# A change to a kernel

A Trainium2 kernel in Tile. Each change is traced through the code before it is run; then its result is given, and at the end why.

## The kernel

This version passes the check below.

~~~python
from contextlib import ExitStack
import concourse.bass as bass
import concourse.tile as tile
from concourse import mybir
from concourse.bass import ts
from concourse.masks import make_identity
from concourse._compat import with_exitstack
F32 = mybir.dt.float32
AF = mybir.ActivationFunctionType
ALU = mybir.AluOpType
AX = mybir.AxisListType
PSUM = bass.MemoryType.PSUM
DRAM = bass.MemoryType.DRAM
P = 128
EPS = 1e-5
GW = 512
TG = GW // P
A11, A12, A22, S1, S2, S3, S4 = range(7)
DONE = (0, 3, 2, 1)
class Pump:
    def __init__(self):
        self.jobs = []
        self.rate = 1
        self.gate = None
        self.owed = 0
    def add(self, gen):
        self.jobs.append(gen)
    def mark(self):
        self.gate = self.jobs[-1] if self.jobs else None
    def pass_mark(self):
        while self.gate in self.jobs:
            self.step(1)
    def step(self, n=1):
        self.owed += n
        n, self.owed = int(self.owed), self.owed - int(self.owed)
        while n > 0 and self.jobs:
            try:
                next(self.jobs[0])
                n -= 1
            except StopIteration:
                self.jobs.pop(0)
    def drain(self):
        while self.jobs:
            self.step(1)
@with_exitstack
def kernel_body(
    ctx: ExitStack,
    tc: tile.TileContext,
    x: bass.AP,
    xT: bass.AP,
    blocks: bass.AP,
    emb: bass.AP,
    embT: bass.AP,
    w_l0: bass.AP,
    b_l0: bass.AP,
    w_l1: bass.AP,
    w_self: bass.AP,
    w_neigh: bass.AP,
    b_l2: bass.AP,
    w_l3: bass.AP,
    b_l3: bass.AP,
    out: bass.AP,
):
    nc = tc.nc
    N, BF = x.shape
    D = emb.shape[2]
    F = b_l0.shape[1]
    B = BF // F
    NT = N // P
    NG = N // GW
    NP = B // 2
    DH = D // 2
    RING = 4
    BLK = TG * GW
    big = ctx.enter_context(tc.tile_pool(name="big", bufs=1))
    const = ctx.enter_context(tc.tile_pool(name="const", bufs=1))
    small = ctx.enter_context(tc.tile_pool(name="small", bufs=1))
    ring = ctx.enter_context(tc.tile_pool(name="ring", bufs=RING))
    ring2 = None
    sums = ctx.enter_context(tc.tile_pool(name="sums", bufs=1))
    dram = ctx.enter_context(tc.tile_pool(name="dram", bufs=1, space=DRAM))
    t1T = dram.tile([NP, P, N], F32, tag="t1T", name="t1T")
    pump = Pump()
    first = ExitStack()
    xy = big.tile([P, NT, 2, BF], F32, tag="xy", name="xy")
    x_v = x.rearrange("(t p) c -> p t c", p=P)
    out_v = out.rearrange("(t p) c -> p t c", p=P)
    comb = [dram.tile([8, P, BLK], F32, tag=f"comb{q}", name=f"comb{q}") for q in range(7)]
    def slice_chunk(ns, j, parts=1):
        a = ring.tile([P, NG, TG * P], F32, tag="a", name="a")
        src = blocks[:, j, :, ns].rearrange("i p m n -> p i (m n)")
        for c in range(parts):
            cols = ts(c, TG * P // parts)
            nc.sync.dma_start(a[:, :, cols], src[:, :, cols])
        return a
    chunks = {}
    for j in range(NG):
        chunks[0, j] = slice_chunk(0, j, 1 if j else 2)
        for k in range(1 if j else TG):
            tq = slice(j * TG, (j + 1) * TG) if j else slice(k, k + 1)
            nc.scalar.dma_start(xy[:, tq, 0, :], x_v[:, tq, :])
    ident = const.tile([P, P], F32, tag="ident", name="ident")
    make_identity(nc, ident)
    W1A, W1B, W2N, W2S, W3X, W3A, W3AA = range(7)
    wd = const.tile([P, 7, P], F32, tag="wd", name="wd")
    b2 = const.tile([P, F], F32, tag="b2", name="b2")
    b3 = const.tile([P, F], F32, tag="b3", name="b3")
    def xcol(slot, t, p):
        return xy[:, t, slot, ts(p, 2 * F)]
    loads = 0
    banks = 0
    p_mm2 = None
    def load(q, s):
        nonlocal loads
        loads += 1
        pool = ring2 if ring2 is not None and loads > RING and loads % (RING + 3) > RING else ring
        a = pool.tile([P, TG, TG, P], F32, tag="a", name="a")
        if q in (A11, A12, A22) and s < 4:
            i, j = {A11: (0, 0), A12: (0, 2), A22: (2, 2)}[q]
            nc.sync.dma_start(a, blocks[i + s // 2, j + s % 2])
        else:
            nc.sync.dma_start(a, comb[q][s].rearrange("p (n m c) -> p n m c", n=TG, m=TG))
        return a
    def product(src, feature, between=None, rate=1, own=None):
        def quarter(h, c):
            return xy[:, h * NT // 2 : (h + 1) * NT // 2, src, c * 4 * F : (c + 1) * 4 * F]
        def add(out, a, b, op=ALU.add):
            nc.vector.tensor_tensor(out, a, b, op)
            return out
        def new_t():
            return sums.tile([P, NT // 2, 4 * F], F32, tag="T", name="T", bufs=3)
        def new_c():
            return sums.tile([P, 4, GW], F32, tag="C", name="C", bufs=4)
        def inner(q, b, finish):
            b11, b12, b21, b22 = (
                b[:, hm * TG : (hm + 1) * TG, ts(hc, 2 * F)] for hm in range(2) for hc in range(2)
            )
            def new():
                return sums.tile([P, TG, 2 * F], F32, tag="t", name="t", bufs=5)
            t1 = add(new(), b12, b11, ALU.subtract)
            t2 = add(new(), b22, t1, ALU.subtract)
            t3 = add(new(), b22, b12, ALU.subtract)
            t4 = add(new(), b21, t2, ALU.subtract)
            def mul(ps, s, xb, start, stop=True):
                a = load(q, s)
                for m in range(TG):
                    nc.tensor.matmul(
                        ps, xb[:, m, :], a[:, :, m, :], start=(start and m == 0),
                        stop=(m == TG - 1), skip_group_check=True,
                    )
                pump.step(pump.rate)
            def bank(n):
                nonlocal banks
                banks += 1
                pool = p_mm if p_mm2 is None or banks % 3 else p_mm2
                return pool.tile([P, GW], F32, tag="mm", name=f"mm{n}")
            pa, pb = bank("a"), bank("b")
            mul(pa, 0, b11, True)
            p1 = sums.tile([P, GW], F32, tag="p1", name="p1")
            nc.scalar.copy(p1, pa)
            mul(pb, 5, t2, True)
            u2 = add(sums.tile([P, GW], F32, tag="u2", name="u2"), pb, p1)
            mul(pa, 1, b21, False)
            finish(0, pa, None, None)
            mul(pb, 6, t3, False)
            u3 = add(sums.tile([P, GW], F32, tag="u3", name="u3"), pb, p1)
            pc = bank("c")
            mul(pc, 4, t1, True)
            finish(3, pc, u3, u3)
            mul(pb, 3, t4, False)
            finish(2, pb, p1, u3)
            mul(pc, 7, b22, False)
            finish(1, pc, u2, u2)
        def fresh(c):
            def finish(blk, ps, plus, tmp):
                if plus is None:
                    nc.scalar.copy(c[:, blk, :], ps)
                else:
                    add(c[:, blk, :], ps, plus)
            return finish
        def onto(c, base, give=None):
            def finish(blk, ps, plus, tmp):
                if plus is None:
                    add(c[:, blk, :], ps, base[:, blk, :])
                else:
                    add(tmp, ps, plus)
                    add(c[:, blk, :], tmp, base[:, blk, :])
                if give is not None:
                    hand_over(c, *give, blk)
            return finish
        def hand_over(c, ih, ch, blk):
            pump.add(feature(2 * ih + blk // 2, 2 * ch + blk % 2, c[:, blk, :]))
        def prior(ih, ch):
            if own is not None:
                for blk in DONE:
                    pump.add(own(2 * ih + blk // 2, 2 * ch + blk % 2))
        b11, b12, b21, b22 = (quarter(h, c) for h in range(2) for c in range(2))
        pump.pass_mark()
        u, v = new_c(), new_c()
        inner(A11, b11, fresh(u))
        t1 = add(new_t(), b12, b11, ALU.subtract)
        inner(S1, t1, fresh(v))
        pump.drain()
        pump.rate = rate
        if between is not None:
            between()
        t2 = add(new_t(), b22, t1, ALU.subtract)
        prior(0, 0)
        c = new_c()
        inner(A12, b21, onto(c, u, (0, 0)))
        t3 = add(new_t(), b22, b12, ALU.subtract)
        t4 = add(new_t(), b21, t2, ALU.subtract)
        prior(0, 1)
        prior(1, 0)
        inner(S2, t2, onto(u, u))
        c = new_c()
        add(c, u, v)
        inner(S4, b22, onto(c, c, (0, 1)))
        pump.mark()
        prior(1, 1)
        inner(S3, t3, onto(u, u))
        add(v, v, u)
        for blk in DONE:
            hand_over(v, 1, 1, blk)
        inner(A22, t4, onto(u, u, (1, 0)))
    def to_nodes(dst, pool, tiles, p, hT):
        pt = pool.tile([P, TG, P], F32, tag="pt", name="pt_n")
        for k in range(TG):
            nc.tensor.transpose(pt[:, k, :], hT[:, ts(k, P)], ident)
        nc.scalar.copy(xy[:, tiles, dst, ts(p, 2 * F)], pt)
    def layernorm(i, p0, n, slot, mean=False, store=False):
        cols = slice(p0 * 2 * F, (p0 + n) * 2 * F)
        tiles = slice(i * TG, (i + 1) * TG)
        shape = [P, TG, 2 * n, F]
        v = xy[:, tiles, slot, cols].rearrange("p t (b f) -> p t b f", f=F)
        def new(tag, shape=shape[:3], bufs=1):
            return small.tile(shape, F32, tag=f"{tag}{n}", name=tag, bufs=bufs)
        if mean:
            sm = new("sm")
            nc.vector.tensor_reduce(sm, v, AX.X, ALU.add)
            nc.vector.scalar_tensor_tensor(
                v, sm.unsqueeze(3).to_broadcast(shape), -1.0 / F, v, ALU.mult, ALU.add
            )
        sq = small.tile([P, TG, 4, F], F32, tag="sq", name="sq")[:, :, : 2 * n, :]
        nc.scalar.activation(sq, v, AF.Square)
        yield
        ss = new("ss")
        nc.vector.tensor_reduce(ss, sq, AX.X, ALU.add)
        nc.vector.tensor_scalar(ss, ss, 1.0 / F, EPS, ALU.mult, ALU.add)
        rs = new("rs")
        nc.vector.reciprocal(rs, ss)
        nc.scalar.activation(rs, rs, AF.Sqrt)
        nw = new("nw")
        nc.vector.tensor_tensor(nw, rs, rs, ALU.mult)
        nc.vector.scalar_tensor_tensor(nw, nw, -0.5, ss, ALU.mult, ALU.mult)
        nc.vector.scalar_tensor_tensor(rs, nw, 1.5, rs, ALU.add, ALU.mult)
        nc.vector.tensor_tensor(v, v, rs.unsqueeze(3).to_broadcast(shape), ALU.mult)
        if store:
            nc.sync.dma_start(out_v[:, tiles, cols], xy[:, tiles, slot, cols])
        yield
    def then(feature, slot, single=(), **kw):
        seen = set()
        def both(i, p, hT):
            yield from feature(i, p, hT)
            seen.add((i, p))
            if (i // 2, p // 2) in single:
                yield from layernorm(i, p, 1, slot, **kw)
            elif (i, p ^ 1) in seen:
                yield from layernorm(i, p - p % 2, 2, slot, **kw)
        return both
    if True:
        l0 = first.enter_context(tc.tile_pool(name="l0", bufs=1))
        e_sb = l0.tile([P, NT, D], F32, tag="e_sb", name="e_sb")
        nc.gpsimd.dma_start(e_sb, emb)
        wn = l0.tile([P, 3, D, F], F32, tag="wn", name="wn")
        def center(w, half=slice(0, P)):
            shape = list(w.shape)
            m = small.tile([P, shape[1]], F32, tag="wm", name="wm")[half]
            nc.vector.tensor_reduce(m, w, AX.X, ALU.add)
            nc.vector.scalar_tensor_tensor(
                w, m.unsqueeze(2).to_broadcast(shape), -1.0 / F, w, ALU.mult, ALU.add
            )
        def load_weights():
            for k in range(2):
                nc.sync.dma_start(wn[k * F : (k + 1) * F], w_l0.rearrange("n i d o -> i n d o"))
            nc.gpsimd.memset(wd, 0.0)
            w3 = l0.tile([P, 5, F], F32, tag="tT", name="w3", bufs=2)
            for k in range(2):
                half = slice(k * F, (k + 1) * F)
                for i, src in ((W1A, w_l1[0]), (W1B, w_l1[1]), (W2N, w_neigh), (W2S, w_self)):
                    nc.sync.dma_start(wd[half, i, half], src)
                nc.sync.dma_start(w3[half], w_l3.rearrange("(k i) o -> i k o", i=F))
            nc.sync.dma_start(b2, b_l2.to_broadcast([P, F]))
            nc.sync.dma_start(b3, b_l3.to_broadcast([P, F]))
            return w3
        def sum_weights(w3):
            nc.vector.tensor_tensor(wn[:, 0], wn[:, 0], wn[:, 2], ALU.subtract)
            nc.vector.tensor_scalar(wn[:, 2], wn[:, 2], 2.0, None, ALU.mult)
            for k in range(2):
                half = slice(k * F, (k + 1) * F)
                nc.vector.tensor_tensor(wd[half, W3A, half], w3[half, 1], w3[half, 3], ALU.add)
                nc.vector.tensor_tensor(w3[half, 2], w3[half, 2], w3[half, 4], ALU.add)
                nc.vector.tensor_tensor(wd[half, W3X, half], w3[half, 0], w3[half, 2], ALU.subtract)
                nc.vector.tensor_scalar(wd[half, W3AA, half], w3[half, 2], 2.0, None, ALU.mult)
            for k in range(2):
                half = slice(k * F, (k + 1) * F)
                center(wd[half, W2N:, half], half)
            for w in (W2S, W3X):
                nc.vector.tensor_tensor(wd[:, w, :], wd[:, w, :], ident, ALU.add)
            center(wn.rearrange("p n d o -> p (n d) o"))
            center(b2.unsqueeze(1))
            center(b3.unsqueeze(1))
        def prepare(ns, ch):
            def add(out, a, b, op=ALU.add):
                nc.vector.tensor_tensor(out, a, b, op)
            def keep(q, s0, src):
                dst = comb[q][s0 : s0 + 4].rearrange("s p (n c) -> p s n c", n=TG)
                nc.gpsimd.dma_start(dst[:, :, ns], src)
            def inner(q, q00, q01, q10, q11):
                s = sums.tile([P, 4, GW], F32, tag="C", name="si", bufs=4)
                add(s[:, 0], q10, q11)
                add(s[:, 1], s[:, 0], q00, ALU.subtract)
                add(s[:, 2], q00, q10, ALU.subtract)
                add(s[:, 3], q01, s[:, 1], ALU.subtract)
                keep(q, 4, s)
            def raw(I, J):
                return [ch[2 * J + b][:, 2 * I + a] for a in range(2) for b in range(2)]
            def outer(a, b, op):
                s = sums.tile([P, 2, 2, GW], F32, tag="T", name="so", bufs=3)
                for c in range(2):
                    add(s[:, :, c], a(c), b(c), op)
                return s
            def rq(I, J):
                return lambda c: ch[2 * J + c][:, 2 * I : 2 * I + 2]
            def sq(s):
                return lambda c: s[:, :, c]
            def put(q, s):
                flat = s.rearrange("p a b c -> p (a b) c")
                keep(q, 0, flat)
                inner(q, *(flat[:, k] for k in range(4)))
            inner(A11, *raw(0, 0))
            inner(A12, *raw(0, 1))
            inner(A22, *raw(1, 1))
            s1 = outer(rq(1, 0), rq(1, 1), ALU.add)
            put(S1, s1)
            s2 = outer(sq(s1), rq(0, 0), ALU.subtract)
            put(S2, s2)
            s4 = outer(rq(0, 1), sq(s2), ALU.subtract)
            put(S4, s4)
            s3 = outer(rq(0, 0), rq(1, 0), ALU.subtract)
            put(S3, s3)
        with tc.tile_pool(name="p_n", bufs=4, space=PSUM) as p_n, tc.tile_pool(
            name="p_tn", bufs=2, space=PSUM
        ) as p_tn, tc.tile_pool(name="p_b", bufs=1, space=PSUM) as p_b:
            bias0 = sums.tile([D, F], F32, tag="p1", name="bias0")
            nc.gpsimd.dma_start(bias0, b_l0)
            pb = p_b.tile([P, NT, F], F32, tag="pb", name="pb")
            for g in range(NG):
                eT = l0.tile([D, GW], F32, tag="xT", name="eT", bufs=2)
                nc.gpsimd.dma_start(eT, embT[:, ts(g, GW)])
                for k in range(TG):
                    nc.tensor.matmul(pb[:, g * TG + k, :], eT[:, ts(k, P)], bias0, start=True, stop=True)
            for ns in range(TG):
                tiles = slice(ns, NT, TG)
                ps = [p_n.tile([P, GW], F32, tag="mm", name="ps_n") for p in range(NP)]
                ch = [chunks.pop((ns, j)) for j in range(NG)]
                prepare(ns, ch)
                if ns == 1:
                    sum_weights(w3)
                for j in range(NG):
                    steps = [(p, m) for p in range(NP) for m in range(TG)]
                    if ns == 0 and j == 0:
                        steps = [(p, m) for m in range(TG) for p in range(NP)]
                    for k, (p, m) in enumerate(steps):
                        nc.tensor.matmul(
                            ps[p],
                            xcol(0, TG * j + m, p),
                            ch[j][:, :, ts(m, P)],
                            start=(j == 0 and m == 0),
                            stop=(j == NG - 1 and m == TG - 1),
                            skip_group_check=True,
                        )
                        if k % TG == TG - 1:
                            pump.step()
                    if ns == TG - 1:
                        v = xy[:, j * TG : (j + 1) * TG, 0, :].rearrange("p t (b f) -> p t b f", f=F)
                        bias = pb[:, j * TG : (j + 1) * TG, :].unsqueeze(2).to_broadcast([P, TG, B, F])
                        nc.vector.tensor_tensor(v, v, bias, ALU.add)
                        sm = small.tile([P, TG, B], F32, tag="xm", name="xm")
                        nc.vector.tensor_reduce(sm, v, AX.X, ALU.add)
                        nc.vector.scalar_tensor_tensor(
                            v, sm.unsqueeze(3).to_broadcast([P, TG, B, F]), -1.0 / F, v, ALU.mult, ALU.add
                        )
                for p in range(NP):
                    hT = sums.tile([P, GW], F32, tag=f"u{2 + p % 2}", name="hT")
                    nc.scalar.copy(hT, ps[p])
                    nc.sync.dma_start(
                        t1T[p].rearrange("f (i n c) -> f i n c", i=NG, n=TG)[:, :, ns],
                        hT.rearrange("f (i c) -> f i c", i=NG),
                    )
                    def back(p=p, hT=hT, tiles=tiles):
                        to_nodes(1, p_tn, tiles, p, hT)
                        yield
                    pump.add(back())
                if ns + 1 < TG:
                    for j in range(NG):
                        chunks[ns + 1, j] = slice_chunk(ns + 1, j)
                if ns == 0:
                    w3 = load_weights()
            pump.drain()
        p_mm = ctx.enter_context(tc.tile_pool(name="p_mm", bufs=2, space=PSUM))
        if True:
            p_y = first.enter_context(tc.tile_pool(name="p_y", bufs=3, space=PSUM))
            order = [
                (2 * ih + k // 2, 2 * ch + k % 2)
                for ih, ch in ((0, 0), (0, 1), (1, 1), (1, 0)) for k in DONE
            ]
            fetched = {}
            def fetch(k):
                if k < len(order):
                    i, p = order[k]
                    fetched[i, p] = [l0.tile([P, GW], F32, tag=n, name=n, bufs=2) for n in ("xT", "tT")]
                    for tile_, src in zip(fetched[i, p], (xT, t1T)):
                        nc.sync.dma_start(tile_, src[p][:, ts(i, GW)])
            def feature0(g, p, hT):
                if (g, p) == order[0]:
                    fetch(0)
                fetch(order.index((g, p)) + 1)
                terms = fetched.pop((g, p)) + [hT]
                for k in range(TG):
                    t = g * TG + k
                    acc = xy[:, t, 0, ts(p, 2 * F)].rearrange("p (b f) -> p b f", f=F)
                    s = l0.tile([P, DH, 2, F], F32, tag="s", name="s", bufs=2)
                    for h in range(2):
                        y = p_y.tile([P, 2, DH * F], F32, tag="y", name="y")
                        for n in range(3):
                            for b in range(2):
                                half = slice(b * F, (b + 1) * F)
                                nc.tensor.matmul(
                                    y[:, b, :], terms[n][half, ts(k, P)],
                                    wn[half, n, h * DH : (h + 1) * DH, :],
                                    start=(n == 0), stop=(n == 2),
                                )
                        for d in range(DH):
                            e = e_sb[:, t, h * DH + d : h * DH + d + 1]
                            if h == 0:
                                nc.vector.scalar_tensor_tensor(
                                    acc, y[:, :, ts(d, F)], e, acc, ALU.mult, ALU.add
                                )
                            else:
                                nc.scalar.activation(s[:, d], y[:, :, ts(d, F)], AF.Copy, scale=e)
                        if h == 0:
                            yield
                    n = DH // 2
                    while n:
                        nc.gpsimd.tensor_tensor(s[:, :n], s[:, :n], s[:, n : 2 * n], ALU.add)
                        n //= 2
                    nc.gpsimd.tensor_tensor(acc, acc, s[:, 0], ALU.add)
                    yield
            product(1, then(feature0, 0), rate=4)
    late = p_t = p_z = None
    def to_late():
        nonlocal late, p_t, p_z, p_mm2, ring2, loads
        first.close()
        late = ctx.enter_context(tc.tile_pool(name="late", bufs=1))
        ring2 = ctx.enter_context(tc.tile_pool(name="ring2", bufs=3))
        loads = 0
        p_mm2 = ctx.enter_context(tc.tile_pool(name="p_mm2", bufs=1, space=PSUM))
        p_t = ctx.enter_context(tc.tile_pool(name="p_t2", bufs=2, space=PSUM))
        p_z = ctx.enter_context(tc.tile_pool(name="p_z", bufs=2, space=PSUM))
    def pair_transposed(g, p, slot):
        pt = p_t.tile([P, GW], F32, tag="pt", name="pt2")
        for k in range(TG):
            nc.tensor.transpose(pt[:, ts(k, P)], xy[:, g * TG + k, slot, ts(p, 2 * F)], ident)
        xT = late.tile([P, GW], F32, tag="xT", name="xT", bufs=2)
        nc.scalar.copy(xT, pt)
        return xT
    def project(terms):
        z = p_z.tile([P, TG, P], F32, tag="z", name="z")
        for k in range(TG):
            for n, (aT, w) in enumerate(terms):
                nc.tensor.matmul(
                    z[:, k, :], aT[:, ts(k, P)], wd[:, w, :],
                    start=(n == 0), stop=(n == len(terms) - 1),
                )
        return z
    def part(g, p, slot):
        return xy[:, g * TG : (g + 1) * TG, slot, ts(p, 2 * F)]
    def feature1a(g, p, hT):
        nc.scalar.activation(part(g, p, 1), project([(hT, W1A)]), AF.Relu)
        yield
    def feature1b(g, p, hT):
        z = project([(hT, W1B)])
        nc.vector.scalar_tensor_tensor(part(g, p, 0), z, 0.0, part(g, p, 0), ALU.max, ALU.add)
        yield
    product(0, feature1a, to_late)
    product(1, then(feature1b, 0, mean=True))
    def own_term(slot, w, b):
        def own(g, p):
            xT = pair_transposed(g, p, slot)
            yield
            z = project([(xT, w)])
            bias = b.unsqueeze(1).unsqueeze(1).to_broadcast([P, TG, 2, F])
            nc.vector.tensor_tensor(
                part(g, p, 1).rearrange("p t (b f) -> p t b f", f=F),
                z.rearrange("p t (b f) -> p t b f", f=F), bias, ALU.add,
            )
            yield
        return own
    def add_term(g, p, hT, w):
        nc.vector.tensor_tensor(part(g, p, 1), project([(hT, w)]), part(g, p, 1), ALU.add)
    def feature2(g, p, hT):
        add_term(g, p, hT, W2N)
        yield
    product(0, then(feature2, 1), own=own_term(0, W2S, b2), rate=1.5)
    def feature3a(g, p, hT):
        to_nodes(0, p_t, slice(g * TG, (g + 1) * TG), p, hT)
        add_term(g, p, hT, W3A)
        yield
    def feature3(g, p, hT):
        add_term(g, p, hT, W3AA)
        yield
    product(1, feature3a, own=own_term(1, W3X, b3), rate=2)
    product(0, then(feature3, 1, single=[(1, 0)], store=True), rate=2)
    pump.drain()
def kernel(
    x, adj, L0_gnn_embedding, L0_gnn_weight, L0_gnn_bias, L1_gnn_net_params,
    L2_gnn_weight_self, L2_gnn_weight_neighbor, L2_gnn_bias, L3_gnn_weight, L3_gnn_bias,
):
    import numpy as np
    import concourse.bacc as bacc
    from concourse.bass_utils import run_bass_kernel_spmd
    x = np.asarray(x)
    B, N, F = x.shape
    cut = np.asarray(adj).reshape(4, 4, 128, 4, 4, 128)
    layout = [
        ("x", x.transpose(1, 0, 2).reshape(N, B * F)),
        ("xT", x.transpose(0, 2, 1).reshape(B // 2, 2 * F, N)),
        ("blocks", cut.transpose(0, 3, 5, 1, 4, 2)),
        ("emb", np.asarray(L0_gnn_embedding).reshape(N // 128, 128, -1).transpose(1, 0, 2)),
        ("embT", np.asarray(L0_gnn_embedding).T),
        ("w_l0", np.asarray(L0_gnn_weight).transpose(1, 2, 0, 3)),
        ("b_l0", np.asarray(L0_gnn_bias)),
        ("w_l1", np.asarray(L1_gnn_net_params).reshape(2, F, F)),
        ("w_self", np.asarray(L2_gnn_weight_self)),
        ("w_neigh", np.asarray(L2_gnn_weight_neighbor)),
        ("b_l2", np.asarray(L2_gnn_bias).reshape(1, F)),
        ("w_l3", np.asarray(L3_gnn_weight)),
        ("b_l3", np.asarray(L3_gnn_bias).reshape(1, F)),
    ]
    nc = bacc.Bacc("TRN2", target_bir_lowering=False, num_devices=1)
    arrays, args = {}, []
    for name, a in layout:
        a = np.ascontiguousarray(a)
        arrays[f"in_{name}"] = a
        args.append(
            nc.dram_tensor(f"in_{name}", a.shape, mybir.dt.from_np(a.dtype), kind="ExternalInput").ap()
        )
    args.append(nc.dram_tensor("out", (N, B * F), F32, kind="ExternalOutput").ap())
    with tile.TileContext(nc) as tc:
        kernel_body(tc, *args)
    r = run_bass_kernel_spmd(nc, [arrays], core_ids=[0])
    o = np.asarray(r.results[0]["out"])
    return np.ascontiguousarray(o.reshape(N, B, F).transpose(1, 0, 2))
~~~

## The check

Each version is built for the chip and then run in the instruction-level simulator with its race detector on. The run must end, and the outputs must be finite and agree with the reference within bounds. A version can fail by a data race, a semaphore race, a deadlock, NaN or inf, wrong values, a read of memory that it has not written, or a refusal by the build. The simulator fills memory that was never written with NaN and refuses most reads of bytes that still belong to an earlier tile. Tile gives a tile its slot at its first write; tiles of one tag take their slots in the order in which the code first writes them, while other ready work may be reordered; a deadlock over slots is found when the kernel is built. The race detector takes semaphore waits and drains, with what follows from them, as order. Queue order serves between TensorE's matmuls and transposes, except in the row-tile case below; on another engine it does not order a compute instruction's write after an earlier compute instruction's read, whatever the distance. It also counts as data races, when nothing orders them, two engines on one PSUM bank and 32-partition quadrant, reads included; two matmuls from different row tiles of one tiling mode into one bank and quadrant; and two Pool instructions in which different Q7 cores both read or both write the same 16 partitions, the cores being counted from each operand's start partition. A wait on an engine's compute instruction covers its earlier compute instructions. Most reads of SBUF or PSUM bytes last written under another tensor's name are refused, padding included.

## Change 1, to the kernel above

~~~diff
--- before.py
+++ after.py
@@ -70,7 +70,7 @@
     NG = N // GW
     NP = B // 2
     DH = D // 2
-    RING = 4
+    RING = 5
     BLK = TG * GW
     big = ctx.enter_context(tc.tile_pool(name="big", bufs=1))
     const = ctx.enter_context(tc.tile_pool(name="const", bufs=1))
@@ -85,28 +85,28 @@
     xy = big.tile([P, NT, 2, BF], F32, tag="xy", name="xy")
     x_v = x.rearrange("(t p) c -> p t c", p=P)
     out_v = out.rearrange("(t p) c -> p t c", p=P)
-    comb = [dram.tile([8, P, BLK], F32, tag=f"comb{q}", name=f"comb{q}") for q in range(7)]
-    def slice_chunk(ns, j, parts=1):
-        a = ring.tile([P, NG, TG * P], F32, tag="a", name="a")
-        src = blocks[:, j, :, ns].rearrange("i p m n -> p i (m n)")
-        for c in range(parts):
-            cols = ts(c, TG * P // parts)
-            nc.sync.dma_start(a[:, :, cols], src[:, :, cols])
-        return a
-    chunks = {}
-    for j in range(NG):
-        chunks[0, j] = slice_chunk(0, j, 1 if j else 2)
-        for k in range(1 if j else TG):
-            tq = slice(j * TG, (j + 1) * TG) if j else slice(k, k + 1)
-            nc.scalar.dma_start(xy[:, tq, 0, :], x_v[:, tq, :])
+    comb = [dram.tile([7, P, BLK], F32, tag=f"comb{q}", name=f"comb{q}") for q in range(7)]
+    def slice_chunk():
+        return ring.tile([P, NG, TG * P], F32, tag="a", name="a")
+    def load_slice(a, ns, j, rows=slice(0, NG)):
+        nc.sync.dma_start(a[:, rows], blocks[rows, j, :, ns].rearrange("i p m n -> p i (m n)"))
+    HT, HB = NT // 2, BF // 2
+    chunks = {(0, j): slice_chunk() for j in range(NG)}
+    for rows in (slice(0, NG // 2), slice(NG // 2, NG)):
+        for j in range(NG):
+            load_slice(chunks[0, j], 0, j, rows)
+    for c in range(2):
+        for h in range(2):
+            n = 4 if h == c == 0 else 1
+            for k in range(n):
+                tq = slice(h * HT + k * HT // n, h * HT + (k + 1) * HT // n)
+                nc.scalar.dma_start(xy[:, tq, 0, ts(c, HB)], x_v[:, tq, ts(c, HB)])
     ident = const.tile([P, P], F32, tag="ident", name="ident")
     make_identity(nc, ident)
     W1A, W1B, W2N, W2S, W3X, W3A, W3AA = range(7)
     wd = const.tile([P, 7, P], F32, tag="wd", name="wd")
     b2 = const.tile([P, F], F32, tag="b2", name="b2")
     b3 = const.tile([P, F], F32, tag="b3", name="b3")
-    def xcol(slot, t, p):
-        return xy[:, t, slot, ts(p, 2 * F)]
     loads = 0
     banks = 0
     p_mm2 = None
@@ -128,7 +128,7 @@
             nc.vector.tensor_tensor(out, a, b, op)
             return out
         def new_t():
-            return sums.tile([P, NT // 2, 4 * F], F32, tag="T", name="T", bufs=3)
+            return sums.tile([P, NT // 2, 4 * F], F32, tag="T", name="T", bufs=2)
         def new_c():
             return sums.tile([P, 4, GW], F32, tag="C", name="C", bufs=4)
         def inner(q, b, finish):
@@ -136,19 +136,21 @@
                 b[:, hm * TG : (hm + 1) * TG, ts(hc, 2 * F)] for hm in range(2) for hc in range(2)
             )
             def new():
-                return sums.tile([P, TG, 2 * F], F32, tag="t", name="t", bufs=5)
+                return sums.tile([P, TG, 2 * F], F32, tag="t", name="t", bufs=4)
             t1 = add(new(), b12, b11, ALU.subtract)
             t2 = add(new(), b22, t1, ALU.subtract)
             t3 = add(new(), b22, b12, ALU.subtract)
             t4 = add(new(), b21, t2, ALU.subtract)
-            def mul(ps, s, xb, start, stop=True):
-                a = load(q, s)
+            def mul(ps, s, xb, start, a=None):
+                if a is None:
+                    a = load(q, s)
                 for m in range(TG):
                     nc.tensor.matmul(
                         ps, xb[:, m, :], a[:, :, m, :], start=(start and m == 0),
                         stop=(m == TG - 1), skip_group_check=True,
                     )
                 pump.step(pump.rate)
+                return a
             def bank(n):
                 nonlocal banks
                 banks += 1
@@ -158,9 +160,11 @@
             mul(pa, 0, b11, True)
             p1 = sums.tile([P, GW], F32, tag="p1", name="p1")
             nc.scalar.copy(p1, pa)
-            mul(pb, 5, t2, True)
+            s2 = mul(pb, 5, t2, True)
             u2 = add(sums.tile([P, GW], F32, tag="u2", name="u2"), pb, p1)
-            mul(pa, 1, b21, False)
+            s4 = mul(pa, 1, b21, False)
+            for m in range(TG):
+                nc.gpsimd.tensor_tensor(s4[:, :, m, :], s4[:, :, m, :], s2[:, :, m, :], ALU.subtract)
             finish(0, pa, None, None)
             mul(pb, 6, t3, False)
             u3 = add(sums.tile([P, GW], F32, tag="u3", name="u3"), pb, p1)
@@ -169,7 +173,7 @@
             finish(3, pc, u3, u3)
             mul(pb, 3, t4, False)
             finish(2, pb, p1, u3)
-            mul(pc, 7, b22, False)
+            mul(pc, 7, b22, False, s4)
             finish(1, pc, u2, u2)
         def fresh(c):
             def finish(blk, ps, plus, tmp):
@@ -209,20 +213,20 @@
         c = new_c()
         inner(A12, b21, onto(c, u, (0, 0)))
         t3 = add(new_t(), b22, b12, ALU.subtract)
-        t4 = add(new_t(), b21, t2, ALU.subtract)
         prior(0, 1)
-        prior(1, 0)
         inner(S2, t2, onto(u, u))
+        add(t2, b21, t2, ALU.subtract)
         c = new_c()
         add(c, u, v)
         inner(S4, b22, onto(c, c, (0, 1)))
         pump.mark()
         prior(1, 1)
+        prior(1, 0)
         inner(S3, t3, onto(u, u))
         add(v, v, u)
         for blk in DONE:
             hand_over(v, 1, 1, blk)
-        inner(A22, t4, onto(u, u, (1, 0)))
+        inner(A22, t2, onto(u, u, (1, 0)))
     def to_nodes(dst, pool, tiles, p, hT):
         pt = pool.tile([P, TG, P], F32, tag="pt", name="pt_n")
         for k in range(TG):
@@ -284,7 +288,7 @@
             for k in range(2):
                 nc.sync.dma_start(wn[k * F : (k + 1) * F], w_l0.rearrange("n i d o -> i n d o"))
             nc.gpsimd.memset(wd, 0.0)
-            w3 = l0.tile([P, 5, F], F32, tag="tT", name="w3", bufs=2)
+            w3 = l1.tile([P, 5, F], F32, tag="w3", name="w3")
             for k in range(2):
                 half = slice(k * F, (k + 1) * F)
                 for i, src in ((W1A, w_l1[0]), (W1B, w_l1[1]), (W2N, w_neigh), (W2S, w_self)):
@@ -310,106 +314,167 @@
             center(wn.rearrange("p n d o -> p (n d) o"))
             center(b2.unsqueeze(1))
             center(b3.unsqueeze(1))
-        def prepare(ns, ch):
-            def add(out, a, b, op=ALU.add):
-                nc.vector.tensor_tensor(out, a, b, op)
-            def keep(q, s0, src):
-                dst = comb[q][s0 : s0 + 4].rearrange("s p (n c) -> p s n c", n=TG)
-                nc.gpsimd.dma_start(dst[:, :, ns], src)
-            def inner(q, q00, q01, q10, q11):
-                s = sums.tile([P, 4, GW], F32, tag="C", name="si", bufs=4)
-                add(s[:, 0], q10, q11)
-                add(s[:, 1], s[:, 0], q00, ALU.subtract)
-                add(s[:, 2], q00, q10, ALU.subtract)
-                add(s[:, 3], q01, s[:, 1], ALU.subtract)
-                keep(q, 4, s)
-            def raw(I, J):
-                return [ch[2 * J + b][:, 2 * I + a] for a in range(2) for b in range(2)]
-            def outer(a, b, op):
-                s = sums.tile([P, 2, 2, GW], F32, tag="T", name="so", bufs=3)
-                for c in range(2):
-                    add(s[:, :, c], a(c), b(c), op)
-                return s
-            def rq(I, J):
-                return lambda c: ch[2 * J + c][:, 2 * I : 2 * I + 2]
-            def sq(s):
-                return lambda c: s[:, :, c]
-            def put(q, s):
-                flat = s.rearrange("p a b c -> p (a b) c")
-                keep(q, 0, flat)
-                inner(q, *(flat[:, k] for k in range(4)))
-            inner(A11, *raw(0, 0))
-            inner(A12, *raw(0, 1))
-            inner(A22, *raw(1, 1))
-            s1 = outer(rq(1, 0), rq(1, 1), ALU.add)
-            put(S1, s1)
-            s2 = outer(sq(s1), rq(0, 0), ALU.subtract)
-            put(S2, s2)
-            s4 = outer(rq(0, 1), sq(s2), ALU.subtract)
-            put(S4, s4)
-            s3 = outer(rq(0, 0), rq(1, 0), ALU.subtract)
-            put(S3, s3)
+        def vadd(out, a, b, op=ALU.add):
+            nc.vector.tensor_tensor(out, a, b, op)
+            return out
+        def quarter(h, c):
+            return xy[:, h * HT : (h + 1) * HT, 0, ts(c, HB)]
+        b11, b12, b21, b22 = (quarter(h, c) for h in range(2) for c in range(2))
         with tc.tile_pool(name="p_n", bufs=4, space=PSUM) as p_n, tc.tile_pool(
             name="p_tn", bufs=2, space=PSUM
-        ) as p_tn, tc.tile_pool(name="p_b", bufs=1, space=PSUM) as p_b:
-            bias0 = sums.tile([D, F], F32, tag="p1", name="bias0")
-            nc.gpsimd.dma_start(bias0, b_l0)
+        ) as p_tn, tc.tile_pool(name="p_b", bufs=1, space=PSUM) as p_b, tc.tile_pool(
+            name="l1", bufs=1
+        ) as l1:
             pb = p_b.tile([P, NT, F], F32, tag="pb", name="pb")
-            for g in range(NG):
-                eT = l0.tile([D, GW], F32, tag="xT", name="eT", bufs=2)
-                nc.gpsimd.dma_start(eT, embT[:, ts(g, GW)])
-                for k in range(TG):
-                    nc.tensor.matmul(pb[:, g * TG + k, :], eT[:, ts(k, P)], bias0, start=True, stop=True)
+            def biases():
+                bias0 = sums.tile([D, 1, F], F32, tag="p1", name="bias0")
+                nc.sync.dma_start(bias0, b_l0.unsqueeze(1))
+                center(bias0, slice(0, D))
+                for g in range(NG):
+                    eT = sums.tile([D, GW], F32, tag="t", name="eT", bufs=4)
+                    nc.sync.dma_start(eT, embT[:, ts(g, GW)])
+                    for k in range(TG):
+                        nc.tensor.matmul(
+                            pb[:, g * TG + k, :], eT[:, ts(k, P)], bias0[:, 0], start=True, stop=True
+                        )
+            def add_bias(h, c):
+                v = quarter(h, c).rearrange("p t (b f) -> p t b f", f=F)
+                bias = pb[:, h * HT : (h + 1) * HT, :].unsqueeze(2).to_broadcast([P, HT, B // 2, F])
+                nc.vector.tensor_tensor(v, v, bias, ALU.add)
+            def zero_mean(t0, c):
+                v = xy[:, t0 : t0 + TG, 0, ts(c, HB)].rearrange("p t (b f) -> p t b f", f=F)
+                sm = small.tile([P, TG, B // 2], F32, tag="sm2", name="xm")
+                nc.vector.tensor_reduce(sm, v, AX.X, ALU.add)
+                nc.vector.scalar_tensor_tensor(
+                    v, sm.unsqueeze(3).to_broadcast([P, TG, B // 2, F]), -1.0 / F, v, ALU.mult, ALU.add
+                )
+                yield
+            tx = [sums.tile([P, HT, HB], F32, tag="C", name=f"tx{k}", bufs=4) for k in range(4)]
             for ns in range(TG):
-                tiles = slice(ns, NT, TG)
-                ps = [p_n.tile([P, GW], F32, tag="mm", name="ps_n") for p in range(NP)]
                 ch = [chunks.pop((ns, j)) for j in range(NG)]
-                prepare(ns, ch)
+                if ns + 1 < TG:
+                    for j in range(NG):
+                        chunks[ns + 1, j] = slice_chunk()
+                        load_slice(chunks[ns + 1, j], ns + 1, j)
+                if ns == 0:
+                    w3 = load_weights()
+                def raw(I, J):
+                    return lambda b: ch[2 * J + b][:, 2 * I : 2 * I + 2]
+                def part(s):
+                    return lambda b: s[:, :, b]
+                def outer(a, b, op):
+                    s = sums.tile([P, 2, 2, GW], F32, tag="T", name="so", bufs=2)
+                    for c in range(2):
+                        vadd(s[:, :, c], a(c), b(c), op)
+                    return part(s)
+                def keep(q, s0, n, src):
+                    dst = comb[q][s0 : s0 + n].rearrange("s p (n c) -> p s n c", n=TG)
+                    nc.gpsimd.dma_start(dst[:, :, ns], src)
+                def inner(q, col):
+                    (q00, q10), (q01, q11) = ([col(b)[:, a] for a in range(2)] for b in range(2))
+                    s = l1.tile([P, 3, GW], F32, tag="si", name="si", bufs=2)
+                    vadd(s[:, 0], q10, q11)
+                    vadd(s[:, 1], s[:, 0], q00, ALU.subtract)
+                    vadd(s[:, 2], q00, q10, ALU.subtract)
+                    keep(q, 4, 3, s)
+                def put(q, col):
+                    keep(q, 0, 1, col(0)[:, 0:1])
+                    for a in range(2):
+                        keep(q, 1 + 2 * a, 1, col(1)[:, a : a + 1])
+                    inner(q, col)
+                def mul(ps, col, xb, start, arriving=False):
+                    steps = [(pc, t) for pc in range(2) for t in range(HT)]
+                    if arriving:
+                        steps = [(pc, t) for t in range(HT) for pc in range(2)]
+                    for k, (pc, t) in enumerate(steps):
+                        nc.tensor.matmul(
+                            ps[:, ts(pc, 2 * P)], xb[:, t, ts(pc, 2 * F)],
+                            col(t // TG)[:, :, ts(t % TG, P)],
+                            start=(start and t == 0), stop=(t == HT - 1), skip_group_check=True,
+                        )
+                        if k % TG == TG - 1:
+                            pump.step(0.5)
+                def bank(n):
+                    return p_n.tile([P, GW], F32, tag="mm", name=f"n{n}")
+                def finish(blk, ps, plus):
+                    I, c = blk // 2, blk % 2
+                    hT = sums.tile([P, 2, 2, P], F32, tag="t", name="hT", bufs=4)
+                    flat = hT.rearrange("f q a n -> f (q a n)")
+                    if plus is None:
+                        nc.scalar.copy(flat, ps)
+                    else:
+                        vadd(flat, ps, plus)
+                    dst = t1T[2 * c : 2 * c + 2].rearrange("q f (i n c) -> f q i n c", i=NG, n=TG)
+                    for pc in range(2):
+                        nc.scalar.dma_start(dst[:, pc, 2 * I : 2 * I + 2, ns], hT[:, pc])
+                    def back():
+                        pt = p_tn.tile([P, 2, 2, P], F32, tag="pt", name="pt_n")
+                        for a in range(2):
+                            for pc in range(2):
+                                nc.tensor.transpose(pt[:, a, pc, :], hT[:, pc, a, :], ident)
+                        tiles = slice(2 * I * TG + ns, (2 * I + 2) * TG, TG)
+                        nc.scalar.copy(
+                            xy[:, tiles, 1, ts(c, HB)], pt.rearrange("p a q f -> p a (q f)")
+                        )
+                        yield
+                    pump.add(back())
+                last = ns == TG - 1
+                early = ns == 0
+                pa, pb_, pc_ = (bank(n) for n in "abc")
+                mul(pa, raw(0, 0), b11, True, early)
+                p1 = sums.tile([P, GW], F32, tag="p1", name="p1")
+                nc.scalar.copy(p1, pa)
+                inner(A11, raw(0, 0))
+                if early:
+                    mul(pa, raw(0, 1), b21, False)
+                    finish(0, pa, None)
+                    inner(A12, raw(0, 1))
+                    vadd(tx[0], b12, b11, ALU.subtract)
+                s1 = outer(raw(1, 0), raw(1, 1), ALU.add)
+                mul(pc_, s1, tx[0], True)
+                if early:
+                    vadd(tx[1], b22, tx[0], ALU.subtract)
+                s2 = outer(s1, raw(0, 0), ALU.subtract)
+                put(S1, s1)
+                if not early:
+                    mul(pa, raw(0, 1), b21, False)
+                    finish(0, pa, None)
+                if last:
+                    add_bias(0, 0)
+                    add_bias(0, 1)
+                    add_bias(1, 0)
+                mul(pb_, s2, tx[1], True)
+                u2 = vadd(sums.tile([P, GW], F32, tag="u2", name="u2"), pb_, p1)
+                if early:
+                    vadd(tx[2], b22, b12, ALU.subtract)
+                    vadd(tx[3], b21, tx[1], ALU.subtract)
+                s3 = outer(raw(0, 0), raw(1, 0), ALU.subtract)
+                put(S2, s2)
+                mul(pb_, s3, tx[2], False)
+                u3 = vadd(sums.tile([P, GW], F32, tag="u3", name="u3"), pb_, p1)
+                finish(3, pc_, u3)
+                s4 = outer(raw(0, 1), s2, ALU.subtract)
+                if not early:
+                    inner(A12, raw(0, 1))
+                inner(A22, raw(1, 1))
+                put(S3, s3)
+                mul(pb_, raw(1, 1), tx[3], False)
+                finish(2, pb_, p1)
+                put(S4, s4)
+                mul(pc_, s4, b22, False)
+                finish(1, pc_, u2)
+                if early:
+                    biases()
                 if ns == 1:
                     sum_weights(w3)
-                for j in range(NG):
-                    steps = [(p, m) for p in range(NP) for m in range(TG)]
-                    if ns == 0 and j == 0:
-                        steps = [(p, m) for m in range(TG) for p in range(NP)]
-                    for k, (p, m) in enumerate(steps):
-                        nc.tensor.matmul(
-                            ps[p],
-                            xcol(0, TG * j + m, p),
-                            ch[j][:, :, ts(m, P)],
-                            start=(j == 0 and m == 0),
-                            stop=(j == NG - 1 and m == TG - 1),
-                            skip_group_check=True,
-                        )
-                        if k % TG == TG - 1:
-                            pump.step()
-                    if ns == TG - 1:
-                        v = xy[:, j * TG : (j + 1) * TG, 0, :].rearrange("p t (b f) -> p t b f", f=F)
-                        bias = pb[:, j * TG : (j + 1) * TG, :].unsqueeze(2).to_broadcast([P, TG, B, F])
-                        nc.vector.tensor_tensor(v, v, bias, ALU.add)
-                        sm = small.tile([P, TG, B], F32, tag="xm", name="xm")
-                        nc.vector.tensor_reduce(sm, v, AX.X, ALU.add)
-                        nc.vector.scalar_tensor_tensor(
-                            v, sm.unsqueeze(3).to_broadcast([P, TG, B, F]), -1.0 / F, v, ALU.mult, ALU.add
-                        )
-                for p in range(NP):
-                    hT = sums.tile([P, GW], F32, tag=f"u{2 + p % 2}", name="hT")
-                    nc.scalar.copy(hT, ps[p])
-                    nc.sync.dma_start(
-                        t1T[p].rearrange("f (i n c) -> f i n c", i=NG, n=TG)[:, :, ns],
-                        hT.rearrange("f (i c) -> f i c", i=NG),
-                    )
-                    def back(p=p, hT=hT, tiles=tiles):
-                        to_nodes(1, p_tn, tiles, p, hT)
-                        yield
-                    pump.add(back())
-                if ns + 1 < TG:
-                    for j in range(NG):
-                        chunks[ns + 1, j] = slice_chunk(ns + 1, j)
-                if ns == 0:
-                    w3 = load_weights()
+            add_bias(1, 1)
             pump.drain()
+            for c in range(2):
+                for t0 in range(0, NT, TG):
+                    pump.add(zero_mean(t0, c))
         p_mm = ctx.enter_context(tc.tile_pool(name="p_mm", bufs=2, space=PSUM))
         if True:
+            l0y = first.enter_context(tc.tile_pool(name="l0y", bufs=1))
             p_y = first.enter_context(tc.tile_pool(name="p_y", bufs=3, space=PSUM))
             order = [
                 (2 * ih + k // 2, 2 * ch + k % 2)
@@ -419,7 +484,7 @@
             def fetch(k):
                 if k < len(order):
                     i, p = order[k]
-                    fetched[i, p] = [l0.tile([P, GW], F32, tag=n, name=n, bufs=2) for n in ("xT", "tT")]
+                    fetched[i, p] = [l0y.tile([P, GW], F32, tag=n, name=n, bufs=2) for n in ("xT", "tT")]
                     for tile_, src in zip(fetched[i, p], (xT, t1T)):
                         nc.sync.dma_start(tile_, src[p][:, ts(i, GW)])
             def feature0(g, p, hT):
@@ -430,7 +495,7 @@
                 for k in range(TG):
                     t = g * TG + k
                     acc = xy[:, t, 0, ts(p, 2 * F)].rearrange("p (b f) -> p b f", f=F)
-                    s = l0.tile([P, DH, 2, F], F32, tag="s", name="s", bufs=2)
+                    s = l0y.tile([P, DH, 2, F], F32, tag="s", name="s", bufs=2)
                     for h in range(2):
                         y = p_y.tile([P, 2, DH * F], F32, tag="y", name="y")
                         for n in range(3):
~~~

### Trace

1. Diff, in order.
 - `RING` 4→5, tag "a".
 - `comb` 8→7 slots. Chunk loads are split by rows; x loads are split by column half.
 - `product`: tag "T" 3→2, tag "t" 5→4. `mul` may reuse a loaded tile. Slot 7 is rebuilt on Pool as `s4 - s2`. `t4` is replaced by `t2` in place. `prior(1, 0)` moves later.
 - `w3` moves to pool `l1`; "xT", "tT", "s" move to `l0y`.
 - The first layer becomes a Strassen-like loop over `ns` with banks `pa`, `pb_`, `pc_`, `tx` in tag "C", `si` in `l1`, `hT` in tag "t", and a deferred `back()`.
 - The bias is centered and added late; `zero_mean` is deferred through the pump.

2. Shapes. `cut` gives N=2048, so NT=16, NG=4 and TG=4. `order` uses p in 0..3, so NP=4 and B=8; 2F=128 gives F=64 and BF=512. `y[:, b, :]` takes row tiles 0-63 and 64-127, and three `y` tiles sit beside two `p_mm` banks, which fits D=16, with 512 columns per b.

3. Space. The ring gains 8 KiB, "T" loses 8 and "t" loses 2. `l0` gives up 16 KiB of "xT", "tT" and "s". `l1` takes 1280 B + 12 KiB, and after it closes `l0y` takes 16 KiB. No phase exceeds the old peak. PSUM: p_n 4, p_tn 2, p_b 2 (4 KiB of `pb`), 8 banks in all. This fits.

4. Is a comb slot read that nobody writes? Reads use s = 0, 5, 1, 6, 4, 3. `put` writes 0 (q00), 1 and 3 (q01, q11) and 4..6. For A11, A12 and A22, slots below 4 come from `blocks` and 4..6 from `inner`. Slot 2 is neither written nor read. The old slot 7 was q01 minus s[1], that is slot 1 minus slot 5, which the Pool subtraction forms. Its operands are SBUF and each Q7 core stays on its own partitions. Closed by `keep(q, 4, 3, s)` and the slot list.

5. Can tag "T" with 2 slots deadlock? Per `ns` the order is s1, s2, s3, s4. s3 takes s1's slot, as all s1 readers come earlier. s4 reads s2, so s2 cannot free for it; s3 must. The readers of s3 are `mul(pb_, s3, ...)` and `put(S3, s3)`. The latter is written after s4 but depends on nothing of s4, so it is ready work that may go first, as may the two `inner` calls ahead of it in tag `si`. There is no cycle. In `product`, t3 takes t1's slot after `inner(S1, t1, ...)` and t2's formation. In-place `add(t2, b21, t2, ...)` follows `inner(S2, t2, ...)`.

6. Ring: with 5 slots, three of the four chunks for ns+1 wait for chunks of ns, whose users do not need those loads. Tag "t": at most four `hT` tiles are live, and `eT` frees at its matmuls. No cycle.

7. Does the late bias touch x too early? At ns=3, `add_bias` on b11, b12 and b21 comes after both `pa` products; `tx` was formed at ns=0; b22 gets its bias after `mul(pc_, s4, b22, False)`. This is sound. `zero_mean` runs by `pump.drain()` inside `product(1, ...)`, before `feature0` jobs exist.

8. Moved `prior(1, 0)`: for `own_term(1, ...)` it overwrites b21 only after `add(t2, b21, ...)`, its last read. It still precedes the (1,0) hand-over. Closed.

9. Accumulation in the new `mul`: `start=(start and t == 0)` for each `pc`, with `ps[:, ts(pc, 2 * P)]`, both halves in one 2 KiB bank. The Trainium skill's PSUM page says that a first matmul clears the written-bits of the whole bank on the quadrants it writes. At ns=0 (`arriving`), t=0: pc=0 starts and writes columns 0-255; pc=1 starts and clears their bits. At t=1, pc=0 has start False and overwrites, so the t=0 term is lost. At later ns, the order (pc, t) leaves columns 0-255 complete but with clear bits; `mul(pa, raw(0, 1), b21, False)` then overwrites that half instead of adding. The same holds for `pb_` and `pc_`. This gives finite wrong sums on every schedule.

10. Which `ns` does `back` use? `finish` evaluates `dst[..., ns]` at once. But `tiles = slice(2 * I * TG + ns, (2 * I + 2) * TG, TG)` stands inside the generator `back`, whose body runs only at `next`. `I`, `c` and `hT` belong to that `finish` call; `ns` is the loop variable of `kernel_body`, read when the job runs. The old code bound `tiles=tiles`.

11. Pump trips. Each `mul` has 16 matmuls, four calls of `pump.step(0.5)`, hence two jobs. Jobs of `finish(0)`, `finish(3)` and `finish(2)` are each followed by a `mul` in the same trip and run there: after `finish(2, ...)` comes `mul(pc_, s4, ...)`. After `finish(1, pc_, u2)` no `mul` remains, and `biases()` and `sum_weights` do not step. So that job runs in the first `mul` of the next trip.
 - ns=0: its block 1 (I=0, c=1) runs with ns=1 and writes tiles 1 and 5, not 0 and 4.
 - ns=1: writes tiles 2 and 6.
 - ns=2: writes tiles 3 and 7.
 - ns=3: runs in `pump.drain()` with ns=3, tiles 3 and 7 again.

12. Who else writes `xy[:, 0, 1, 256:512]` and `xy[:, 4, 1, 256:512]`? The x loads fill slot 0 only; `finish(0)` has c=0; `finish(2)` and `finish(3)` have I=1, tiles 8 and up; `feature1a` writes slot 1 only in the following product. Nothing writes those bytes earlier. `product(1, then(feature0, 0), rate=4)` takes b12 = `quarter(0, 1)`, tiles 0..7, columns 256..511 of slot 1, and `t1 = add(new_t(), b12, b11, ALU.subtract)` reads tiles 0 and 4. `xy` holds those bytes under its own name, so they are simply unwritten, filled with NaN.

13. Ranking. The clear of a shared bank (step 9) spoils sums on every schedule but stays finite. The late-bound `ns` (steps 10-12) leaves two tiles unwritten on every schedule, and their read in `t1` is met before any comparison with the reference. The forecast is a read of never-written memory, which would otherwise show as NaN; wrong values come behind it.

Verdict before the run: it reads memory that it has not written, or goes out of bounds (chance of passing: 2 in 100).

### Result

The version read memory that it had not written, or went out of bounds.

~~~text
RuntimeError: Attempt to read data for sbuf tensor xy_73 (id: 6) accessed memory that's partially uninitialized
~~~

## Trying a fix

Steps 10 to 12 found it: `back` reads `ns` late, so tiles 0 and 4 of slot 1 stay unwritten in columns 256 to 511, the likely part of `xy_73` (id 6) refused. Binding `ns` at definition cures it. Step 9's second start per bank is mended too.

~~~diff
--- before.py
+++ after.py
@@ -391,5 +391,5 @@
                             ps[:, ts(pc, 2 * P)], xb[:, t, ts(pc, 2 * F)],
                             col(t // TG)[:, :, ts(t % TG, P)],
-                            start=(start and t == 0), stop=(t == HT - 1), skip_group_check=True,
+                            start=(start and t == 0 and pc == 0), stop=(t == HT - 1), skip_group_check=True,
                         )
                         if k % TG == TG - 1:
@@ -408,5 +408,5 @@
                     for pc in range(2):
                         nc.scalar.dma_start(dst[:, pc, 2 * I : 2 * I + 2, ns], hT[:, pc])
-                    def back():
+                    def back(ns=ns):
                         pt = p_tn.tile([P, 2, 2, P], F32, tag="pt", name="pt_n")
                         for a in range(2):
~~~

Each job now writes the two tiles of its own trip, so slot 1 is complete. One start per bank clears the bits for both halves; the second half's first matmul overwrites, and later ones add. No space changes. The new risk is order: the second half must not run before the start. Both halves at t = 0 wait for the same operands, so code order is likely kept. Chance of passing: 84 in 100.

The patched version passed the check.

The pass confirms both hunks together; neither was tested alone, and the patched version was not run on a chip. The start hunk changes no write to `xy`, so the refused read is cured by the default argument. The default argument cures the lost tiles and adds no order, and the start hunk removes the clear that step 9 found. Neither gives up any part of the change. `pump.drain()` at the end of each trip would also keep `ns` right.

## Why change 1 failed

The deciding rule is Python's late binding, in the code, together with the stated check on unwritten bytes: a generator's body reads a free loop variable when it runs, not when it is queued. Before the change, the default argument `tiles=tiles` protected these lines. A chip would be harmed too: stale bytes stand in two tiles, and others hold another slice's rows (not run).

The trace in hindsight. Steps 10 to 12 decided it, and they hold: late-bound `ns`, the one job per trip that spills over, and the two tiles nobody fills.

Step 7 names the wrong runner, without effect on the finding. `inner(A11, ...)` steps the pump seven times at rate 1, so seven of the eight `zero_mean` bodies run there and the last in `inner(S1, ...)`, before `pump.drain()`. Step 2's D=16 is inferred from PSUM room, since the shape of `emb` is not printed; nothing in the finding rests on it.

Step 9's second fault, two starts in one bank, follows from the Trainium skill's PSUM page. The first run ended before any value was compared, and the patched version mends both faults at once, so no run shows that one alone. The pass of the patched version also settles, for this check, the space and slot doubts of steps 3, 5 and 6.

To carry over. When work is moved into a deferred generator, list every loop variable its body reads and find the trip in which each queued job actually runs. Then check that each destination index is still written, and with the data meant for it.
